# A change to a kernel

A Trainium2 kernel in raw Bass. Each change is traced through the code before it is run; then its result is given, and at the end why.

## The inputs

From the reference program:

~~~python
kernel_name = 'mk_adaln_ffn_d2_seqx_r4_a31d63'
~~~

The reference program's inputs, by name, type and shape:

~~~text
x: float32 [32, 64, 1024]
itok_B_0_15: int32 [32]
L0_cond_weights: float32 [16, 64, 64]
L0_ffn_w12: float32 [2048, 1024]
L0_ffn_b12: float32 [2048]
L0_ffn_w3: float32 [1024, 1024]
L0_ffn_b3: float32 [1024]
L1_cond_W: float32 [1024, 1024]
L1_cond_lora_A: float32 [16, 1024, 16]
L1_cond_lora_B: float32 [16, 16, 1024]
L1_ffn_W_org: float32 [1024, 1024]
L1_ffn_lora_down: float32 [8, 1024, 64]
L1_ffn_lora_up: float32 [8, 64, 1024]
L1_ffn_lora_keys: float32 [8, 128]
L1_ffn_Wq: float32 [128, 1024]
~~~

## The kernel

This version passes the check below. Parts that the changes do not touch are left out, as marked.

~~~python
from contextlib import ExitStack
import concourse.bass as bass
from concourse import mybir
from concourse.alu_op_type import AluOpType as ALU
F32 = mybir.dt.float32
F32R = mybir.dt.float32r
I32 = mybir.dt.int32
ACT = mybir.ActivationFunctionType
AX_X = mybir.AxisListType.X
P = 128
B, S, D = 32, 64, 1024
K = D // P
HALVES = 2
TOK = B * S // HALVES
TN = 512
TILES = TOK // TN
BT = TN // S
BH = TOK // S
PAIRS = BH // 2
RANK = 16
E, ER = 8, 64
KE = E * ER // P
NCOND = 16
COND = 0
UPGATE = COND + PAIRS
DOWN = UPGATE + 2 * K
LORA_A = DOWN + K
LINEAR = LORA_A + TILES
EXPERT_IN = LINEAR + K
FINAL = EXPERT_IN + KE
UNITS = FINAL + K + K // 2
USES = UNITS // 2
LOADS = USES - 1
BANK_USES = [22, 22, 21, 21, 2, 2]
FULLS = [22, 4, 21, 0, 1]
USE_UPGATE, USE_DOWN, USE_LINEAR, USE_EXPERT = 0, 8, 12, 16
USE_FINAL = [18, 18, 17, 17]
EXPERT_BANK = [0, 2, 4, 0]
EXPERT_USE = [16, 16, 1, 17]
EXPERT_FILL = [17, 17, 1, 18]
FINAL_FILL = [19, 1, 18]
KEY = 128
SCORE_SCALE = 1.0 / (S * KEY ** 0.5)
USE_XR = 0
def build(nc, x_pairs, x_t, idx, cond_w, w_upgate, b_upgate, w_down, b_down,
          w_linear, lora_a, lora_b, w_org, exp_in, exp_out, keys_t, wq_t, out_t):
    with ExitStack() as ctx:
        def sb(name, shape, dt=F32):
            return ctx.enter_context(nc.sbuf_tensor(name, shape, dt))
        def sem(name):
            return ctx.enter_context(nc.semaphore(name))
        even_hi, even_lo = sb("even_hi", [P, K, TOK], F32R), sb("even_lo", [P, K, TOK], F32R)
# ... lines 53 to 56 left out
        bs = inner[:, :, 1, 0:2 * TILES * P].rearrange("p h (s t m) -> p h s t m", s=2, t=TILES)
        w_hi, w_lo = sb("w_hi", [P, 2, K, P], F32R), sb("w_lo", [P, 2, K, P], F32R)
        w_raw = sb("w_raw", [P, 2, K * P])
        gathered = sb("gathered", [P, TILES, D])
        mix = sb("mix", [P, PAIRS, 2, P], F32R)
        work = sb("work", [P, 4, TN])
        idx_sb = sb("idx_sb", [1, B + BH], I32)
        b_up_sb = sb("b_up_sb", [P, 2 * K])
# ... lines 65 to 73 left out
        coef_rows = sb("coef_rows", [BH, E, ER])
        coef = sb("coef", [P, KE, BH])
        banks = ctx.enter_context(nc.psum_tensor("banks", [P, 8, TN], F32))
        mixed = [banks[:, 4:8, :].rearrange("p a (c m) -> p (a c) m", m=2 * P),
                 banks[:, 0:4, :].rearrange("p a (c m) -> p (a c) m", m=2 * P)]
        h_sum = [work[:, 2 * j:2 * j + 2, :].rearrange("p a (c m) -> p (a c) m", m=P) for j in range(2)]
        router = banks[:, 7, :]
        small_loaded = sem("small_loaded")
        idx_loaded = sem("idx_loaded")
        mix_zeroed = sem("mix_zeroed")
        consts_made = sem("consts_made")
        raw_loaded = [sem(f"raw_loaded{s}") for s in range(2)]
        a_gathered = [sem(f"a_gathered{s}") for s in range(2)]
        w_hi_done = [sem(f"w_hi_done{s}") for s in range(2)]
        w_ready = [sem(f"w_ready{s}") for s in range(2)]
        unit_done = [sem(f"unit_done{s}") for s in range(2)]
        cond_gathered = sem("cond_gathered")
        cond_begun = sem("cond_begun")
        mix_hi_done = sem("mix_hi_done")
        mix_ready = sem("mix_ready")
        b_gathered = sem("b_gathered")
        b_hi_done = sem("b_hi_done")
        b_split = sem("b_split")
        wq_loaded = sem("wq_loaded")
        mixed_copied = sem("mixed_copied")
        h_hi_done = sem("h_hi_done")
        h_ready = [sem(f"h_ready{j}") for j in range(2)]
        mixed_free = [sem(f"mixed_free{j}") for j in range(2)]
        bank_full = [sem(f"bank_full{b}") for b in range(5)]
        bank_free = [sem(f"bank_free{b}") for b in range(6)]
        gated_hi_done = [sem(f"gated_hi_done{t}") for t in range(TILES)]
# ... lines 105 to 113 left out
        q_full = sem("q_full")
# ... lines 115 to 125 left out
        stored = [sem(f"stored{b}") for b in range(4)]
        passed = sem("passed")
        FIRST = 1
        def start_from_one(eng, semaphores):
            for semaphore in semaphores:
                eng.sem_inc(semaphore, FIRST)
        def wait_alone(eng, semaphore, count):
            eng.wait_ge(semaphore, count)
            eng.sem_inc(passed, 1)
        def use(h, u):
            return h * USES + u
        def load_count(h, pair, gather_seen):
            return h * LOADS + pair + 1 - gather_seen
        def tok(t):
            return slice(t * TN, (t + 1) * TN)
        def wait_group(eng, h, b, s, fills, pair):
            if b % 2 == 0:
                eng.wait_ge(bank_full[b], h * FULLS[b] + fills)
            else:
                eng.wait_ge(unit_done[s], FIRST + use(h, pair) + 1)
        def in_order(unit):
            return unit.rearrange("p k m -> p (k m)")
        def as_gathered(raw):
            return raw.rearrange("p (b k r) -> p b k r", k=K, r=RANK)
        def of_gather(unit):
            return unit.rearrange("p k (b r) -> p b k r", r=RANK)
        def chunk(buf, k, t):
            return buf[:, bass.ds(k, 1), tok(t)].rearrange("p a n -> p (a n)")
        def gather_mixing(eng, half, js, semaphore):
            with eng.Fori(0, PAIRS) as pair:
                for j in js:
                    v = eng.value_load(idx_sb[0:1, bass.ds(half * BH + pair * 2 + j, 1)],
                                       min_val=0, max_val=NCOND - 1)
                    eng.dma_start(gathered[j * S:(j + 1) * S, 0, bass.ds(pair * S, S)],
                                  cond_w[v]).then_inc(semaphore, 16)
        def sync_engine(sp):
            sp.dma_start(idx_sb[:, 0:B], idx).then_inc(idx_loaded, 16)
            sp.dma_start(idx_sb[:, B:B + BH], idx[:, 0:BH]).then_inc(idx_loaded, 16)
            def load(h, pair, s, src, seen):
                sp.wait_ge(w_ready[s], FIRST + use(h, pair))
                sp.dma_start(w_raw[:, s, :], src).then_inc(raw_loaded[s], 16)
            def half(h):
                with sp.Fori(0, PAIRS // 2) as i:
                    for s in range(2):
                        load(h, COND // 2 + i, s, x_pairs[h * PAIRS + i * 2 + s], 0)
                with sp.Fori(0, K) as m:
                    for s in range(2):
                        load(h, UPGATE // 2 + m, s, w_upgate[m * 2 + s], 0)
                with sp.Fori(0, K // 2) as i:
                    for s in range(2):
                        load(h, DOWN // 2 + i, s, w_down[i * 2 + s], 0)
                sp.wait_ge(idx_loaded, 32)
                for t in range(TILES):
                    wait_alone(sp, w_ready[t], FIRST + use(h, LORA_A // 2))
                    with sp.Fori(0, BT) as b:
                        v = sp.value_load(idx_sb[0:1, bass.ds(h * BH + t * BT + b, 1)],
                                          min_val=0, max_val=NCOND - 1)
                        sp.dma_start(w_raw[:, t, bass.ds(b * P, P)], lora_a[v]).then_inc(a_gathered[t], 16)
                with sp.Fori(0, K // 2) as i:
                    for s in range(2):
                        load(h, LINEAR // 2 + i, s, w_linear[i * 2 + s], 1)
                for s in range(2):
                    load(h, EXPERT_IN // 2, s, exp_in[s], 1)
                sp.wait_ge(b_split, FIRST + (h + 1) * K)
                sp.dma_start(gathered[:, 0, :], wq_t).then_inc(wq_loaded, 16)
                for s in range(2):
                    load(h, EXPERT_IN // 2 + 1, s, exp_in[2 + s], 1)
                with sp.Fori(0, 2) as q:
                    srcs = [w_org[q * 4], w_org[q * 4 + 1], exp_out[q * 2],
                            w_org[q * 4 + 2], w_org[q * 4 + 3], exp_out[q * 2 + 1]]
                    for j, src in enumerate(srcs):
                        load(h, FINAL // 2 + q * 3 + j // 2, j % 2, src, 1)
            with sp.Fori(0, HALVES) as h:
                half(h)
            load(HALVES, 0, 0, x_pairs[0], 0)
        def pool_engine(pool):
            start_from_one(pool, stored)
            pool.wait_ge(idx_loaded, 32)
            gather_mixing(pool, 0, (1,), cond_gathered)
            for dst, src in ((b_up_sb, b_upgate), (b_dn_sb, b_down), (keys_sb, keys_t)):
                pool.dma_start(dst[:, :], src).then_inc(small_loaded, 16)
            pool.memset(mask[:, :], 1.0).then_inc(consts_made, 1)
            pool.memset(ident[:, :], 0.0).then_inc(consts_made, 1)
            pool.wait_ge(consts_made, 2)
            pool.affine_select(out=mask[:, :], in_=mask[:, :], compare_op=ALU.is_ge, fill=0.0, base=0,
                               pattern=[[-RANK, BT]], channel_multiplier=1).then_inc(consts_made, 1)
            pool.wait_ge(consts_made, 3)
            pool.affine_select(out=mask[:, :], in_=mask[:, :], compare_op=ALU.is_ge, fill=0.0, base=RANK - 1,
                               pattern=[[RANK, BT]], channel_multiplier=-1).then_inc(consts_made, 1)
            pool.affine_select(out=ident[:, :], in_=ident[:, :], compare_op=ALU.not_equal, fill=1.0, base=0,
                               pattern=[[-1, BH]], channel_multiplier=1).then_inc(consts_made, 1)
            def load_xres(h, n, t):
                pool.dma_start(work[:, t, :], x_t[n, :, bass.ds(h * TOK + t * TN, TN)]).then_inc(
                    xres_loaded[t], 16)
            def half(h):
                wait_alone(pool, mix_ready, 2 * h + 2)
                wait_alone(pool, b_split, FIRST + h * K)
                for b in range(BH):
                    v = pool.value_load(idx_sb[0:1, bass.ds(h * BH + b, 1)], min_val=0, max_val=NCOND - 1)
                    r = (b % BT) * RANK
                    pool.dma_start(gathered[r:r + RANK, b // BT, :], lora_b[v]).then_inc(b_gathered, 16)
                for t in range(TILES):
                    pool.wait_ge(bank_free[2 + t], FIRST + h * BANK_USES[2] + USE_DOWN)
                    load_xres(h, 0, t)
                with pool.Fori(0, K // 2 - 1) as i:
                    for j in range(2):
                        for t in range(TILES):
                            b = 2 * j + t
                            pool.wait_ge(bank_free[b], FIRST + h * BANK_USES[b] + USE_DOWN + i + 1)
                            load_xres(h, i * 2 + j + 1, t)
                for t in range(TILES):
                    pool.wait_ge(bank_free[t], FIRST + h * BANK_USES[t] + USE_DOWN + K // 2)
                    load_xres(h, K - 1, t)
                wait_alone(pool, q_full, FIRST + h + 1)
                gather_mixing(pool, h + 1, (0, 1), cond_gathered)
                with pool.Fori(0, K // 2) as i:
                    for b in range(4):
                        pool.wait_ge(out_ready[b], h * (K // 2) + i + 1)
                        pool.dma_start(out_t[i * 2 + b // 2, :, bass.ds(h * TOK + (b % 2) * TN, TN)],
                                       work[:, b, :]).then_inc(out_stored[b], 16)
                    for b in range(4):
                        pool.wait_ge(out_stored[b], (h * (K // 2) + i + 1) * 16)
                        pool.sem_inc(stored[b], 1)
            with pool.Fori(0, HALVES) as h:
                half(h)
        def tensor_engine(pe):
            start_from_one(pe, unit_done + [q_full])
            def product(out, stat_hi, stat_lo, mov_hi, mov_lo, start, stop):
                pe.matmul(out, stat_hi, mov_hi, start=start, stop=False)
                pe.matmul(out, stat_hi, mov_lo, start=False, stop=False)
                return pe.matmul(out, stat_lo, mov_hi, start=False, stop=stop)
            def chunks(b, s, hi, lo, t, count=K, tile0=0, start=True, stop=True, last_wait=None):
                for k in range(count):
                    if k == count - 1 and last_wait is not None:
                        last_wait()
                    last = product(banks[:, b, :], w_hi[:, s, tile0 + k, :], w_lo[:, s, tile0 + k, :],
                                   hi[:, k, tok(t)], lo[:, k, tok(t)],
                                   start and k == 0, stop and k == count - 1)
                return last
            def half(h):
                wait_alone(pe, mix_ready, 2 * h + 2)
                with pe.Fori(0, PAIRS // 2) as i:
                    for j in range(2):
                        pe.wait_ge(w_ready[j], FIRST + use(h, COND // 2 + i) + 1)
                        pe.wait_ge(mixed_free[j], FIRST + h * (PAIRS // 2) + i)
                        if j == 1:
                            pe.wait_ge(bank_free[3], FIRST + h * BANK_USES[3])
                        both = mix[:, bass.ds(i * 2 + j, 1), :, :].rearrange("p a h m -> p (a h m)")
                        for c in range(K):
                            pe.matmul(mixed[j][:, c, :], w_hi[:, j, c, :], both, start=True, stop=False)
                            last = pe.matmul(mixed[j][:, c, :], w_lo[:, j, c, :], both, start=False, stop=True)
                        last.then_inc(unit_done[j], 1)
                for j in range(2):
                    wait_alone(pe, h_ready[j], FIRST + (h + 1) * (PAIRS // 2))
                with pe.Fori(0, K) as m:
                    for s in range(2):
                        pe.wait_ge(w_ready[s], FIRST + use(h, UPGATE // 2 + m) + 1)
                        for t in range(TILES):
                            b = 2 * s + t
                            pe.wait_ge(bank_free[b], FIRST + h * BANK_USES[b] + USE_UPGATE + m)
                            chunks(b, s, even_hi, even_lo, t).then_inc(unit_done[s] if t else bank_full[b], 1)
                with pe.Fori(0, K // 2) as i:
                    for s in range(2):
                        pe.wait_ge(w_ready[s], FIRST + use(h, DOWN // 2 + i) + 1)
                        for t in range(TILES):
                            b = 2 * s + t
                            pe.wait_ge(bank_free[b], FIRST + h * BANK_USES[b] + USE_DOWN + i)
                            pe.wait_ge(gated_ready[t], h * K + K - 1)
                            chunks(b, s, odd_hi, odd_lo, t,
                                   last_wait=lambda: pe.wait_ge(gated_ready[t], h * K + K),
                                   ).then_inc(unit_done[s] if t else bank_full[b], 1)
                for t in range(TILES):
                    pe.wait_ge(w_ready[t], FIRST + use(h, LORA_A // 2) + 1)
                    pe.wait_ge(x1_ready[t], h * K + K - 1)
                    chunks(4 + t, t, even_hi, even_lo, t,
                           last_wait=lambda: pe.wait_ge(x1_ready[t], h * K + K),
                           ).then_inc(unit_done[t], 1)
                with pe.Fori(0, K // 2) as i:
                    for s in range(2):
                        pe.wait_ge(w_ready[s], FIRST + use(h, LINEAR // 2 + i) + 1)
                        for t in range(TILES):
                            b = 2 * s + t
                            pe.wait_ge(bank_free[b], FIRST + h * BANK_USES[b] + USE_LINEAR + i)
                            chunks(b, s, even_hi, even_lo, t, stop=False)
                            pe.wait_ge(xr_ready[t], h + 1)
                            product(banks[:, b, :], bs[:, 0, s, t], bs[:, 1, s, t], xr[:, 0, tok(t)],
                                    xr[:, 1, tok(t)], False, True).then_inc(unit_done[s] if t else bank_full[b], 1)
                for e in range(KE):
# ... lines 314 to 328 left out
                    if e == 0:
                        pe.wait_ge(wq_loaded, (h + 1) * 16)
                        for k in range(K):
                            last = pe.matmul(router[:, 0:BH], gathered[:, 0, k * P:(k + 1) * P],
                                             y_sum[:, k, :], start=(k == 0), stop=(k == K - 1))
                        last.then_inc(q_full, 1)
                    if e == 1:
                        pe.wait_ge(rows_done, h + 1)
                        pe.wait_ge(consts_made, 5)
                        for k in range(KE):
                            rows = coef_rows[:, 2 * k:2 * k + 2, :].rearrange("b e r -> b (e r)")
                            last = pe.matmul(router[:, 64 + k * BH:64 + (k + 1) * BH], rows, ident[:, :],
                                             start=True, stop=True)
                        last.then_inc(coef_full, 1)
                with pe.Fori(0, 2) as q:
                    for j in range(6):
                        s = j % 2
                        pe.wait_ge(w_ready[s], FIRST + use(h, FINAL // 2 + q * 3 + j // 2) + 1)
                        if j % 3 < 2:
                            for t in range(TILES):
                                b = 2 * (j % 3) + t
                                pe.wait_ge(bank_free[b], FIRST + h * BANK_USES[b] + USE_FINAL[b] + q * 2 + j // 3)
                                last = chunks(b, s, odd_hi, odd_lo, t, stop=False)
                            if t == TILES - 1:
                                last.then_inc(unit_done[s], 1)
                        else:
                            for b in range(4):
                                pe.wait_ge(g_ready[b % 2], (h + 1) * KE)
                                last = chunks(b, s, g_hi, g_lo, b % 2, count=KE, tile0=KE * (b // 2),
                                              start=False)
                                last.then_inc(unit_done[s] if b == 3 else bank_full[b], 1)
            with pe.Fori(0, HALVES) as h:
                half(h)
        def scalar_engine(act):
            def split(h, pair, s, seen=0, gather=False):
                if gather:
                    act.wait_ge(a_gathered[s], (h + 1) * BT * 16)
                else:
                    act.wait_ge(raw_loaded[s], load_count(h, pair, seen) * 16)
                act.wait_ge(unit_done[s], FIRST + use(h, pair))
                raw, hi = w_raw[:, s, :], w_hi[:, s, :, :]
                act.copy(of_gather(hi) if gather else in_order(hi), as_gathered(raw) if gather else raw
                         ).then_inc(w_hi_done[s], 1)
            def split_mixing():
                for j in range(2):
                    r = slice(j * S, (j + 1) * S)
                    act.copy(mix[r, :, 0, r], gathered[r, 0, 0:PAIRS * S].rearrange("p (a d) -> p a d", a=PAIRS)
                             ).then_inc(mix_hi_done, 1)
            def half(h):
                for b in range(4):
                    wait_alone(act, stored[b], FIRST + h * (K // 2))
                act.wait_ge(bank_free[3], FIRST + h * BANK_USES[3])
                with act.Fori(0, PAIRS // 2) as i:
                    for j in range(2):
                        split(h, COND // 2 + i + j, 1 - j)
                        act.wait_ge(unit_done[j], FIRST + use(h, COND // 2 + i) + 1)
                        act.wait_ge(h_ready[j], FIRST + h * (PAIRS // 2) + i)
                        act.copy(h_sum[j], mixed[j][:, :, 0:P]).then_inc(mixed_copied, 1)
                    for j in range(2):
                        act.wait_ge(mixed_free[j], FIRST + h * (PAIRS // 2) + i + 1)
                        act.copy(even_hi[:, :, bass.ds((i * 2 + j) * P, P)], h_sum[j]).then_inc(h_hi_done, 1)
                act.wait_ge(small_loaded, 48)
                with act.Fori(0, K) as m:
                    split(h, UPGATE // 2 + m, 1)
                    for t in range(TILES):
                        wait_group(act, h, t, 0, USE_UPGATE + m + 1, UPGATE // 2 + m)
                        act.sem_inc(passed, 1)
                        act.activation(work[:, t, :], banks[:, t, :], ACT.Silu,
                                       bias=b_up_sb[:, bass.ds(m, 1)]).then_inc(bank_free[t], 1)
                    split(h, UPGATE // 2 + m + 1, 0)
                    for t in range(TILES):
                        act.wait_ge(bank_free[2 + t], FIRST + h * BANK_USES[2] + USE_UPGATE + m + 1)
                        act.copy(chunk(odd_hi, m, t),
                                 work[:, 2 + t, :]).then_inc(gated_hi_done[t], 1)
                def down(i, last):
                    for s in range(2):
                        if s == 0:
                            split(h, DOWN // 2 + i, 1)
                        else:
                            split(h, DOWN // 2 + i + 1, 0, gather=last)
                        for t in range(TILES):
                            b = 2 * s + t
                            act.wait_ge(bank_free[b], FIRST + h * BANK_USES[b] + USE_DOWN + i + 1)
                            act.copy(chunk(even_hi, i * 2 + s, t),
                                     work[:, 2 + t, :]).then_inc(x1_hi_done[t], 1)
                with act.Fori(0, K // 2 - 1) as i:
                    down(i, False)
                down(K // 2 - 1, True)
                def split_linear(pair, s, n):
                    act.wait_ge(unit_done[s], FIRST + use(h, pair))
                    act.copy(bs[:, 0, s], gathered[:, :, bass.ds(n * P, P)]).then_inc(b_hi_done, 1)
                    split(h, pair, s, seen=1)
# ... lines 421 to 427 left out
                def linear(i, last):
                    for s in range(2):
# ... lines 430 to 435 left out
                        for t in range(TILES):
                            b = 2 * s + t
                            wait_group(act, h, b, s, USE_LINEAR + i + 1, LINEAR // 2 + i)
                            act.copy(chunk(odd_hi, i * 2 + s, t),
                                     banks[:, b, :]).then_inc(y_hi_done[t], 1)
                with act.Fori(0, K // 2 - 1) as i:
                    linear(i, False)
# ... lines 443 to 448 left out
                def expert_hi(e):
                    for t in range(TILES):
                        b = EXPERT_BANK[e] + t
                        act.wait_ge(bank_free[b], FIRST + h * BANK_USES[b] + EXPERT_USE[e] + 1)
                        act.copy(g_hi[:, e, tok(t)], work[:, 2 + t, :]).then_inc(g_hi_done[t], 1)
                expert_hi(0)
                split(h, EXPERT_IN // 2 + 1, 1, seen=1)
                expert_hi(1)
                split(h, FINAL // 2, 0, seen=1)
                expert_hi(2)
                expert_hi(3)
                act.wait_ge(cond_gathered, (PAIRS + (h + 1) * BH) * 16)
                split_mixing()
                with act.Fori(0, 2) as q:
                    for j in range(1, 7):
                        split(h, FINAL // 2 + q * 3 + j // 2, j % 2, seen=1)
            act.wait_ge(idx_loaded, 32)
            gather_mixing(act, 0, (0,), cond_begun)
            split(0, 0, 0)
            act.wait_ge(mix_zeroed, 1)
            act.wait_ge(cond_begun, PAIRS * 16)
            act.wait_ge(cond_gathered, PAIRS * 16)
            split_mixing()
            with act.Fori(0, HALVES) as h:
                half(h)
        def vector_engine(dve):
            start_from_one(dve, w_ready + [b_split] + mixed_free + h_ready + bank_free)
            def lo(out, value, hi):
                return dve.tensor_tensor(out, value, hi.bitcast(F32), ALU.subtract)
            def split(h, pair, s, gather=False):
                dve.wait_ge(w_hi_done[s], use(h, pair) + 1)
                view, raw = (of_gather, as_gathered(w_raw[:, s, :])) if gather else (in_order, w_raw[:, s, :])
                lo(view(w_lo[:, s, :, :]), raw, view(w_hi[:, s, :, :])).then_inc(w_ready[s], 1)
            dve.memset(mix[:, :, :, :].bitcast(F32), 0.0).then_inc(mix_zeroed, 1)
            dve.wait_ge(mix_zeroed, 1)
            def split_mixing(half):
                for j in range(2):
                    dve.wait_ge(mix_hi_done, 2 * half + j + 1)
                    r = slice(j * S, (j + 1) * S)
                    lo(mix[r, :, 1, r], gathered[r, 0, 0:PAIRS * S].rearrange("p (a d) -> p a d", a=PAIRS),
                       mix[r, :, 0, r]).then_inc(mix_ready, 1)
            def half(h):
                with dve.Fori(0, PAIRS // 2) as i:
                    for j in range(2):
                        split(h, COND // 2 + i + j, 1 - j)
                        dve.wait_ge(mixed_copied, h * PAIRS + i * 2 + j + 1)
                        dve.tensor_tensor(h_sum[j], h_sum[j], mixed[j][:, :, P:2 * P], ALU.add
                                          ).then_inc(mixed_free[j], 1)
                    for j in range(2):
                        dve.wait_ge(h_hi_done, h * PAIRS + i * 2 + j + 1)
                        cols = bass.ds((i * 2 + j) * P, P)
                        lo(even_lo[:, :, cols], h_sum[j], even_hi[:, :, cols]).then_inc(h_ready[j], 1)
                dve.wait_ge(small_loaded, 48)
                with dve.Fori(0, K) as m:
                    split(h, UPGATE // 2 + m, 1)
                    split(h, UPGATE // 2 + m + 1, 0)
                    for t in range(TILES):
                        dve.wait_ge(bank_free[t], FIRST + h * BANK_USES[t] + USE_UPGATE + m + 1)
                        wait_group(dve, h, 2 + t, 1, USE_UPGATE + m + 1, UPGATE // 2 + m)
                        dve.scalar_tensor_tensor(out=work[:, 2 + t, :], in0=banks[:, 2 + t, :],
                                                 scalar=b_up_sb[:, bass.ds(m + K, 1)], in1=work[:, t, :],
                                                 op0=ALU.add, op1=ALU.mult).then_inc(bank_free[2 + t], 1)
                        dve.wait_ge(gated_hi_done[t], h * K + m + 1)
                        lo(chunk(odd_lo, m, t), work[:, 2 + t, :], chunk(odd_hi, m, t)).then_inc(
                            gated_ready[t], 1)
                def down(i, last):
                    for s in range(2):
                        split(h, DOWN // 2 + i + s, 1 - s, gather=last and s == 1)
                        for t in range(TILES):
# ... lines 518 to 520 left out
                            dve.scalar_tensor_tensor(out=work[:, 2 + t, :], in0=banks[:, b, :],
                                                     scalar=b_dn_sb[:, bass.ds(n, 1)], in1=work[:, t, :],
                                                     op0=ALU.add, op1=ALU.add).then_inc(bank_free[b], 1)
                            dve.wait_ge(x1_hi_done[t], h * K + n + 1)
                            lo(chunk(even_lo, n, t), work[:, 2 + t, :], chunk(even_hi, n, t)).then_inc(
                                x1_ready[t], 1)
                with dve.Fori(0, K // 2 - 1) as i:
                    down(i, False)
                down(K // 2 - 1, True)
                def split_linear(pair, s, n):
                    dve.wait_ge(b_hi_done, h * K + n + 1)
                    lo(bs[:, 1, s], gathered[:, :, bass.ds(n * P, P)], bs[:, 0, s]).then_inc(b_split, 1)
                    split(h, pair, s)
# ... lines 534 to 578 left out
                dve.tensor_copy(coef[:, :, :].rearrange("p k b -> p (k b)"),
                                router[:, 64:64 + KE * BH]).then_inc(coef_ready, 1)
                dve.wait_ge(coef_ready, h + 1)
                def expert(e):
                    for t in range(TILES):
                        b = EXPERT_BANK[e] + t
                        wait_group(dve, h, b, e % 2, EXPERT_FILL[e], EXPERT_IN // 2 + e // 2)
                        dve.tensor_tensor(work[:, 2 + t, :].rearrange("p (b n) -> p b n", n=S),
                                          banks[:, b, :].rearrange("p (b n) -> p b n", n=S),
                                          coef[:, e, t * BT:(t + 1) * BT].unsqueeze(2).to_broadcast([P, BT, S]),
                                          ALU.mult).then_inc(bank_free[b], 1)
                        dve.wait_ge(g_hi_done[t], h * KE + e + 1)
                        lo(g_lo[:, e, tok(t)], work[:, 2 + t, :], g_hi[:, e, tok(t)]).then_inc(g_ready[t], 1)
                expert(0)
                split(h, EXPERT_IN // 2 + 1, 1)
                expert(1)
                split(h, FINAL // 2, 0)
                expert(2)
                expert(3)
                split_mixing(h + 1)
                with dve.Fori(0, 2) as q:
                    for j in range(6):
                        split(h, FINAL // 2 + q * 3 + (j + 1) // 2, (j + 1) % 2)
                        if j % 3 < 2:
                            continue
                        for b in range(4):
# ... lines 605 to 608 left out
                            else:
                                dve.wait_ge(unit_done[j % 2], FIRST + use(h, FINAL // 2 + q * 3 + j // 2) + 1)
                            dve.wait_ge(stored[b], FIRST + h * (K // 2) + i)
                            dve.tensor_tensor(work[:, b, :], banks[:, b, :], chunk(even_hi, n, t).bitcast(F32),
                                              ALU.add).then_inc(bank_free[b], 1)
                            dve.wait_ge(bank_free[b], FIRST + h * BANK_USES[b] + USE_FINAL[b] + i + 1)
                            dve.tensor_tensor(work[:, b, :], work[:, b, :], chunk(even_lo, n, t).bitcast(F32),
                                              ALU.add).then_inc(out_ready[b], 1)
            split(0, 0, 0)
            split_mixing(0)
            with dve.Fori(0, HALVES) as h:
                half(h)
        with nc.Block() as block:
            @block.sync
            def _(sp):
                sync_engine(sp)
            @block.gpsimd
            def _(pool):
                pool_engine(pool)
            @block.tensor
            def _(pe):
                tensor_engine(pe)
            @block.scalar
            def _(act):
                scalar_engine(act)
            @block.vector
            def _(dve):
                vector_engine(dve)
def kernel(x, itok_B_0_15, L0_cond_weights, L0_ffn_w12, L0_ffn_b12, L0_ffn_w3, L0_ffn_b3,
# ... lines 638 to 642 left out
    def units(w):
        w = np.asarray(w)
        n = w.shape[1] // P
        return w.reshape(-1, P, n, P).transpose(2, 1, 0, 3).reshape(n, P, -1)
# ... lines 647 to 673 left out
    args = {name: nc.dram_tensor(name + "_in", a.shape, mybir.dt.from_np(a.dtype), kind="ExternalInput").ap()
            for name, a in ins.items()}
    out_t = nc.dram_tensor("out_t", (K, P, B * S), F32, kind="ExternalOutput").ap()
# ... lines 677 to 681 left out
~~~

## The check

Each version is built for the chip and then run in the instruction-level simulator with its race detector on. The run must end, and the outputs must be finite and agree with the reference within bounds. A version can fail by a data race, a semaphore race, a deadlock, NaN or inf, wrong values, a read of memory that it has not written, or a refusal by the build. The simulator fills memory that was never written with NaN and refuses most reads of bytes that still belong to an earlier tile.

## Change 1, to the kernel above

~~~diff
--- before.py
+++ after.py
@@ -21,8 +21,8 @@
 E, ER = 8, 64
 KE = E * ER // P
 NCOND = 16
-COND = 0
-UPGATE = COND + PAIRS
+SHARE = 6
+UPGATE = 0
 DOWN = UPGATE + 2 * K
 LORA_A = DOWN + K
 LINEAR = LORA_A + TILES
@@ -57,8 +57,10 @@
         bs = inner[:, :, 1, 0:2 * TILES * P].rearrange("p h (s t m) -> p h s t m", s=2, t=TILES)
         w_hi, w_lo = sb("w_hi", [P, 2, K, P], F32R), sb("w_lo", [P, 2, K, P], F32R)
         w_raw = sb("w_raw", [P, 2, K * P])
+        x_raw = sb("x_raw", [P, 2, K * P])
         gathered = sb("gathered", [P, TILES, D])
-        mix = sb("mix", [P, PAIRS, 2, P], F32R)
+        x_slots = [x_raw[:, 0, :], x_raw[:, 1, :], gathered[:, 0, :], gathered[:, 1, :]]
+        mix = sb("mix", [P, PAIRS, P])
         work = sb("work", [P, 4, TN])
         idx_sb = sb("idx_sb", [1, B + BH], I32)
         b_up_sb = sb("b_up_sb", [P, 2 * K])
@@ -74,31 +76,27 @@
         coef_rows = sb("coef_rows", [BH, E, ER])
         coef = sb("coef", [P, KE, BH])
         banks = ctx.enter_context(nc.psum_tensor("banks", [P, 8, TN], F32))
-        mixed = [banks[:, 4:8, :].rearrange("p a (c m) -> p (a c) m", m=2 * P),
-                 banks[:, 0:4, :].rearrange("p a (c m) -> p (a c) m", m=2 * P)]
-        h_sum = [work[:, 2 * j:2 * j + 2, :].rearrange("p a (c m) -> p (a c) m", m=P) for j in range(2)]
+        mixed = [banks[:, 4 + 2 * j:6 + 2 * j, :].rearrange("p a (c m) -> p (a c) m", m=P) for j in range(2)]
         router = banks[:, 7, :]
         small_loaded = sem("small_loaded")
         idx_loaded = sem("idx_loaded")
         mix_zeroed = sem("mix_zeroed")
         consts_made = sem("consts_made")
         raw_loaded = [sem(f"raw_loaded{s}") for s in range(2)]
+        x_loaded = [sem(f"x_loaded{c}") for c in range(4)]
         a_gathered = [sem(f"a_gathered{s}") for s in range(2)]
         w_hi_done = [sem(f"w_hi_done{s}") for s in range(2)]
         w_ready = [sem(f"w_ready{s}") for s in range(2)]
         unit_done = [sem(f"unit_done{s}") for s in range(2)]
         cond_gathered = sem("cond_gathered")
         cond_begun = sem("cond_begun")
-        mix_hi_done = sem("mix_hi_done")
-        mix_ready = sem("mix_ready")
         b_gathered = sem("b_gathered")
         b_hi_done = sem("b_hi_done")
         b_split = sem("b_split")
         wq_loaded = sem("wq_loaded")
-        mixed_copied = sem("mixed_copied")
+        mixed_full = [sem(f"mixed_full{j}") for j in range(2)]
         h_hi_done = sem("h_hi_done")
         h_ready = [sem(f"h_ready{j}") for j in range(2)]
-        mixed_free = [sem(f"mixed_free{j}") for j in range(2)]
         bank_full = [sem(f"bank_full{b}") for b in range(5)]
         bank_free = [sem(f"bank_free{b}") for b in range(6)]
         gated_hi_done = [sem(f"gated_hi_done{t}") for t in range(TILES)]
@@ -151,23 +149,30 @@
             return unit.rearrange("p k (b r) -> p b k r", r=RANK)
         def chunk(buf, k, t):
             return buf[:, bass.ds(k, 1), tok(t)].rearrange("p a n -> p (a n)")
-        def gather_mixing(eng, half, js, semaphore):
-            with eng.Fori(0, PAIRS) as pair:
+        def gather_mixing(eng, half, js, semaphore, pairs=(0, PAIRS)):
+            with eng.Fori(*pairs) as pair:
                 for j in js:
                     v = eng.value_load(idx_sb[0:1, bass.ds(half * BH + pair * 2 + j, 1)],
                                        min_val=0, max_val=NCOND - 1)
-                    eng.dma_start(gathered[j * S:(j + 1) * S, 0, bass.ds(pair * S, S)],
+                    r = slice(j * S, (j + 1) * S)
+                    eng.dma_start(mix[r, bass.ds(pair, 1), r].rearrange("p a m -> p (a m)"),
                                   cond_w[v]).then_inc(semaphore, 16)
         def sync_engine(sp):
             sp.dma_start(idx_sb[:, 0:B], idx).then_inc(idx_loaded, 16)
             sp.dma_start(idx_sb[:, B:B + BH], idx[:, 0:BH]).then_inc(idx_loaded, 16)
+            sp.wait_ge(idx_loaded, 32)
+            sp.wait_ge(mix_zeroed, 1)
+            gather_mixing(sp, 0, (0, 1), cond_begun, (SHARE, PAIRS))
             def load(h, pair, s, src, seen):
                 sp.wait_ge(w_ready[s], FIRST + use(h, pair))
                 sp.dma_start(w_raw[:, s, :], src).then_inc(raw_loaded[s], 16)
             def half(h):
-                with sp.Fori(0, PAIRS // 2) as i:
-                    for s in range(2):
-                        load(h, COND // 2 + i, s, x_pairs[h * PAIRS + i * 2 + s], 0)
+                wait_alone(sp, q_full, FIRST + h)
+                wait_alone(sp, b_split, FIRST + h * K)
+                with sp.Fori(0, PAIRS // 4) as q:
+                    for c in range(4):
+                        sp.wait_ge(mixed_full[c % 2], FIRST + h * (PAIRS // 2) + q * (1 + c // 2))
+                        sp.dma_start(x_slots[c], x_pairs[h * PAIRS + q * 4 + c]).then_inc(x_loaded[c], 16)
                 with sp.Fori(0, K) as m:
                     for s in range(2):
                         load(h, UPGATE // 2 + m, s, w_upgate[m * 2 + s], 0)
@@ -197,11 +202,12 @@
                         load(h, FINAL // 2 + q * 3 + j // 2, j % 2, src, 1)
             with sp.Fori(0, HALVES) as h:
                 half(h)
-            load(HALVES, 0, 0, x_pairs[0], 0)
+            load(HALVES, 0, 0, w_upgate[0], 0)
         def pool_engine(pool):
             start_from_one(pool, stored)
             pool.wait_ge(idx_loaded, 32)
-            gather_mixing(pool, 0, (1,), cond_gathered)
+            pool.wait_ge(mix_zeroed, 1)
+            gather_mixing(pool, 0, (1,), cond_gathered, (0, SHARE))
             for dst, src in ((b_up_sb, b_upgate), (b_dn_sb, b_down), (keys_sb, keys_t)):
                 pool.dma_start(dst[:, :], src).then_inc(small_loaded, 16)
             pool.memset(mask[:, :], 1.0).then_inc(consts_made, 1)
@@ -218,12 +224,13 @@
                 pool.dma_start(work[:, t, :], x_t[n, :, bass.ds(h * TOK + t * TN, TN)]).then_inc(
                     xres_loaded[t], 16)
             def half(h):
-                wait_alone(pool, mix_ready, 2 * h + 2)
-                wait_alone(pool, b_split, FIRST + h * K)
+                for j in range(2):
+                    wait_alone(pool, mixed_full[j], FIRST + (h + 1) * (PAIRS // 2))
                 for b in range(BH):
                     v = pool.value_load(idx_sb[0:1, bass.ds(h * BH + b, 1)], min_val=0, max_val=NCOND - 1)
                     r = (b % BT) * RANK
                     pool.dma_start(gathered[r:r + RANK, b // BT, :], lora_b[v]).then_inc(b_gathered, 16)
+                gather_mixing(pool, h + 1, (0, 1), cond_gathered)
                 for t in range(TILES):
                     pool.wait_ge(bank_free[2 + t], FIRST + h * BANK_USES[2] + USE_DOWN)
                     load_xres(h, 0, t)
@@ -236,8 +243,6 @@
                 for t in range(TILES):
                     pool.wait_ge(bank_free[t], FIRST + h * BANK_USES[t] + USE_DOWN + K // 2)
                     load_xres(h, K - 1, t)
-                wait_alone(pool, q_full, FIRST + h + 1)
-                gather_mixing(pool, h + 1, (0, 1), cond_gathered)
                 with pool.Fori(0, K // 2) as i:
                     for b in range(4):
                         pool.wait_ge(out_ready[b], h * (K // 2) + i + 1)
@@ -249,7 +254,7 @@
             with pool.Fori(0, HALVES) as h:
                 half(h)
         def tensor_engine(pe):
-            start_from_one(pe, unit_done + [q_full])
+            start_from_one(pe, unit_done + mixed_full + [q_full])
             def product(out, stat_hi, stat_lo, mov_hi, mov_lo, start, stop):
                 pe.matmul(out, stat_hi, mov_hi, start=start, stop=False)
                 pe.matmul(out, stat_hi, mov_lo, start=False, stop=False)
@@ -263,25 +268,24 @@
                                    start and k == 0, stop and k == count - 1)
                 return last
             def half(h):
-                wait_alone(pe, mix_ready, 2 * h + 2)
-                with pe.Fori(0, PAIRS // 2) as i:
-                    for j in range(2):
-                        pe.wait_ge(w_ready[j], FIRST + use(h, COND // 2 + i) + 1)
-                        pe.wait_ge(mixed_free[j], FIRST + h * (PAIRS // 2) + i)
-                        if j == 1:
-                            pe.wait_ge(bank_free[3], FIRST + h * BANK_USES[3])
-                        both = mix[:, bass.ds(i * 2 + j, 1), :, :].rearrange("p a h m -> p (a h m)")
-                        for c in range(K):
-                            pe.matmul(mixed[j][:, c, :], w_hi[:, j, c, :], both, start=True, stop=False)
-                            last = pe.matmul(mixed[j][:, c, :], w_lo[:, j, c, :], both, start=False, stop=True)
-                        last.then_inc(unit_done[j], 1)
-                for j in range(2):
-                    wait_alone(pe, h_ready[j], FIRST + (h + 1) * (PAIRS // 2))
+                pe.wait_ge(cond_gathered, (h * BH + SHARE) * 16)
+                with pe.Fori(0, PAIRS // 4) as q:
+                    for c in range(4):
+                        j, i = c % 2, q * 2 + c // 2
+                        pe.wait_ge(x_loaded[c], (h * (PAIRS // 4) + q + 1) * 16)
+                        pe.wait_ge(h_ready[j], FIRST + h * (PAIRS // 2) + i)
+                        matrix = mix[:, bass.ds(q * 4 + c, 1), :].rearrange("p a m -> p (a m)")
+                        for k in range(K):
+                            last = pe.matmul(mixed[j][:, k, :], x_slots[c][:, k * P:(k + 1) * P], matrix,
+                                             start=True, stop=True)
+                        last.then_inc(mixed_full[j], 1)
                 with pe.Fori(0, K) as m:
                     for s in range(2):
                         pe.wait_ge(w_ready[s], FIRST + use(h, UPGATE // 2 + m) + 1)
                         for t in range(TILES):
                             b = 2 * s + t
+                            for j in range(2):
+                                pe.wait_ge(h_ready[j], FIRST + h * (PAIRS // 2) + (t + 1) * (PAIRS // 4))
                             pe.wait_ge(bank_free[b], FIRST + h * BANK_USES[b] + USE_UPGATE + m)
                             chunks(b, s, even_hi, even_lo, t).then_inc(unit_done[s] if t else bank_full[b], 1)
                 with pe.Fori(0, K // 2) as i:
@@ -357,36 +361,28 @@
                                 last = chunks(b, s, g_hi, g_lo, b % 2, count=KE, tile0=KE * (b // 2),
                                               start=False)
                                 last.then_inc(unit_done[s] if b == 3 else bank_full[b], 1)
+            pe.wait_ge(cond_begun, (2 * PAIRS - SHARE) * 16)
             with pe.Fori(0, HALVES) as h:
                 half(h)
         def scalar_engine(act):
             def split(h, pair, s, seen=0, gather=False):
+                raw = w_raw[:, s, :]
                 if gather:
                     act.wait_ge(a_gathered[s], (h + 1) * BT * 16)
                 else:
                     act.wait_ge(raw_loaded[s], load_count(h, pair, seen) * 16)
                 act.wait_ge(unit_done[s], FIRST + use(h, pair))
-                raw, hi = w_raw[:, s, :], w_hi[:, s, :, :]
+                hi = w_hi[:, s, :, :]
                 act.copy(of_gather(hi) if gather else in_order(hi), as_gathered(raw) if gather else raw
                          ).then_inc(w_hi_done[s], 1)
-            def split_mixing():
-                for j in range(2):
-                    r = slice(j * S, (j + 1) * S)
-                    act.copy(mix[r, :, 0, r], gathered[r, 0, 0:PAIRS * S].rearrange("p (a d) -> p a d", a=PAIRS)
-                             ).then_inc(mix_hi_done, 1)
             def half(h):
-                for b in range(4):
-                    wait_alone(act, stored[b], FIRST + h * (K // 2))
                 act.wait_ge(bank_free[3], FIRST + h * BANK_USES[3])
                 with act.Fori(0, PAIRS // 2) as i:
                     for j in range(2):
-                        split(h, COND // 2 + i + j, 1 - j)
-                        act.wait_ge(unit_done[j], FIRST + use(h, COND // 2 + i) + 1)
-                        act.wait_ge(h_ready[j], FIRST + h * (PAIRS // 2) + i)
-                        act.copy(h_sum[j], mixed[j][:, :, 0:P]).then_inc(mixed_copied, 1)
-                    for j in range(2):
-                        act.wait_ge(mixed_free[j], FIRST + h * (PAIRS // 2) + i + 1)
-                        act.copy(even_hi[:, :, bass.ds((i * 2 + j) * P, P)], h_sum[j]).then_inc(h_hi_done, 1)
+                        act.wait_ge(mixed_full[j], FIRST + h * (PAIRS // 2) + i + 1)
+                        act.copy(even_hi[:, :, bass.ds((i * 2 + j) * P, P)], mixed[j]).then_inc(h_hi_done, 1)
+                for t in range(TILES):
+                    act.wait_ge(stored[t], FIRST + h * (K // 2))
                 act.wait_ge(small_loaded, 48)
                 with act.Fori(0, K) as m:
                     split(h, UPGATE // 2 + m, 1)
@@ -457,47 +453,33 @@
                 split(h, FINAL // 2, 0, seen=1)
                 expert_hi(2)
                 expert_hi(3)
-                act.wait_ge(cond_gathered, (PAIRS + (h + 1) * BH) * 16)
-                split_mixing()
                 with act.Fori(0, 2) as q:
                     for j in range(1, 7):
                         split(h, FINAL // 2 + q * 3 + j // 2, j % 2, seen=1)
             act.wait_ge(idx_loaded, 32)
-            gather_mixing(act, 0, (0,), cond_begun)
+            act.wait_ge(mix_zeroed, 1)
+            gather_mixing(act, 0, (0,), cond_begun, (0, SHARE))
             split(0, 0, 0)
-            act.wait_ge(mix_zeroed, 1)
-            act.wait_ge(cond_begun, PAIRS * 16)
-            act.wait_ge(cond_gathered, PAIRS * 16)
-            split_mixing()
             with act.Fori(0, HALVES) as h:
                 half(h)
         def vector_engine(dve):
-            start_from_one(dve, w_ready + [b_split] + mixed_free + h_ready + bank_free)
+            start_from_one(dve, w_ready + [b_split] + h_ready + bank_free)
             def lo(out, value, hi):
                 return dve.tensor_tensor(out, value, hi.bitcast(F32), ALU.subtract)
             def split(h, pair, s, gather=False):
                 dve.wait_ge(w_hi_done[s], use(h, pair) + 1)
-                view, raw = (of_gather, as_gathered(w_raw[:, s, :])) if gather else (in_order, w_raw[:, s, :])
+                raw = w_raw[:, s, :]
+                view, raw = (of_gather, as_gathered(raw)) if gather else (in_order, raw)
                 lo(view(w_lo[:, s, :, :]), raw, view(w_hi[:, s, :, :])).then_inc(w_ready[s], 1)
-            dve.memset(mix[:, :, :, :].bitcast(F32), 0.0).then_inc(mix_zeroed, 1)
-            dve.wait_ge(mix_zeroed, 1)
-            def split_mixing(half):
-                for j in range(2):
-                    dve.wait_ge(mix_hi_done, 2 * half + j + 1)
-                    r = slice(j * S, (j + 1) * S)
-                    lo(mix[r, :, 1, r], gathered[r, 0, 0:PAIRS * S].rearrange("p (a d) -> p a d", a=PAIRS),
-                       mix[r, :, 0, r]).then_inc(mix_ready, 1)
+            dve.memset(mix[:, :, :], 0.0).then_inc(mix_zeroed, 1)
             def half(h):
                 with dve.Fori(0, PAIRS // 2) as i:
                     for j in range(2):
-                        split(h, COND // 2 + i + j, 1 - j)
-                        dve.wait_ge(mixed_copied, h * PAIRS + i * 2 + j + 1)
-                        dve.tensor_tensor(h_sum[j], h_sum[j], mixed[j][:, :, P:2 * P], ALU.add
-                                          ).then_inc(mixed_free[j], 1)
-                    for j in range(2):
                         dve.wait_ge(h_hi_done, h * PAIRS + i * 2 + j + 1)
                         cols = bass.ds((i * 2 + j) * P, P)
-                        lo(even_lo[:, :, cols], h_sum[j], even_hi[:, :, cols]).then_inc(h_ready[j], 1)
+                        lo(even_lo[:, :, cols], mixed[j], even_hi[:, :, cols]).then_inc(h_ready[j], 1)
+                for t in range(TILES):
+                    dve.wait_ge(stored[2 + t], FIRST + h * (K // 2))
                 dve.wait_ge(small_loaded, 48)
                 with dve.Fori(0, K) as m:
                     split(h, UPGATE // 2 + m, 1)
@@ -595,7 +577,6 @@
                 split(h, FINAL // 2, 0)
                 expert(2)
                 expert(3)
-                split_mixing(h + 1)
                 with dve.Fori(0, 2) as q:
                     for j in range(6):
                         split(h, FINAL // 2 + q * 3 + (j + 1) // 2, (j + 1) % 2)
@@ -615,7 +596,6 @@
                             dve.tensor_tensor(work[:, b, :], work[:, b, :], chunk(even_lo, n, t).bitcast(F32),
                                               ALU.add).then_inc(out_ready[b], 1)
             split(0, 0, 0)
-            split_mixing(0)
             with dve.Fori(0, HALVES) as h:
                 half(h)
         with nc.Block() as block:
~~~

### Trace

1. Hunks in order.
- Constants: COND goes, SHARE=6, UPGATE=0. With K=8, PAIRS=8, KE=4, TILES=2: DOWN=16, LORA_A=24, LINEAR=26, EXPERT_IN=34, FINAL=38, UNITS=50, USES=25, LOADS=24.
- SBUF: new `x_raw`; `x_slots` aliases `x_raw` and `gathered`; `mix` becomes F32 [P, 8, 128].
- PSUM: `mixed[0]` is banks 4-5, `mixed[1]` banks 6-7; `h_sum` goes. Semaphores `x_loaded`, `mixed_full` in; `mix_hi_done`, `mix_ready`, `mixed_copied`, `mixed_free` out.
- `gather_mixing` writes straight into `mix`, over a range of pairs.
- Sync: gathers pairs 6-7; in each half loads x through four slots, then the weights; the last load is `w_upgate[0]`.
- Pool: gathers pairs 0-5 for j=1; lora_b waits on `mixed_full`; the next half's mixing gather moves earlier.
- Tensor: plain F32 mixing over four slots; `h_ready` waits in the up-gate loop; `cond_begun` wait up front.
- Scalar: copies `mixed` to `even_hi`; `stored` waits move and shrink to two; the final mixing split goes; `split(0, 0, 0)` stays before the halves.
- Vector: `lo` straight from `mixed`; `stored[2 + t]` waits; mixing splits go; `split(0, 0, 0)` stays.

2. Space. `x_raw` adds 2·1024·4 = 8192 bytes per partition and `mix` falls from 8192 to 4096, so the growth is 4096. Several allocations are in the omitted lines, so no total can be formed; nothing printed shows a refusal.

3. Shapes and legality. `mixed[j]` is two banks of 512 columns, seen as 8×128. Each matmul writes one 128-column chunk, inside one bank: k=0..3 in the first, k=4..7 in the second. Both operands are F32, stationary [128,128] and moving [128,128]. Each chunk is a single `start=True, stop=True` matmul, so a later one clearing the bank's bits harms no sum (the Trainium skill's page "PSUM — Partial Sum Buffer" says bits are cleared, not data). The gather destination `mix[r, ds(pair,1), r]` is 64 partitions by 64 elements, inside the tensor. Closed.

4. Is `mix` initialised and fully gathered before its first read? Vector memsets it and raises `mix_zeroed`. Sync, Pool and Scalar all wait `mix_zeroed, 1` before their gathers. `cond_begun` gets 2 pairs × 2 = 4 DMAs from Sync and 6 from Scalar: 10·16 = 160, which is the waited `(2 * PAIRS - SHARE) * 16 = (16-6)*16 = 160`. `cond_gathered` gets 6·16 = 96 from Pool, and Tensor waits 96 at h=0. Both waits need the whole sum so far, so no partial mixture can pass, unless a later gather adds to `cond_gathered` early; Pool's next gather waits for `mixed_full` ≥ 5, after Tensor's reads. Closed.

5. Slot reuse on Sync. The wait is `mixed_full[c % 2] >= FIRST + h * 4 + q * (1 + c // 2)`.
- h=0, q=0: all four need 1, set by `start_from_one`. Four loads go out.
- q=1, c=0 needs `mixed_full[0]` ≥ 2; c=1 needs `mixed_full[1]` ≥ 2; c=2 needs `mixed_full[0]` ≥ 3; c=3 needs `mixed_full[1]` ≥ 3.
Slot 0 is consumed by the first j=0 group and slot 2 by the second, so the counts protect the slots properly. Overwriting is ruled out, but these waits sit on the same queue as the weight loads that follow, so progress needs a trace.

6. Tensor at h=0. c=0: j=0, i=0, `h_ready[0]` ≥ 1 holds; the matmuls run and `mixed_full[0]` becomes 2. c=1: `mixed_full[1]` becomes 2. c=2: j=0, i = 0·2+1 = 1, so `pe.wait_ge(h_ready[j], FIRST + h * (PAIRS // 2) + i)` needs `h_ready[0]` ≥ 2. Who raises it? Only Vector, in `lo(even_lo[:, :, cols], mixed[j], ...).then_inc(h_ready[j], 1)`, inside `half(h)`.

7. Does Vector reach `half(0)`? Before it stands `split(0, 0, 0)`, whose first line is `dve.wait_ge(w_hi_done[s], use(h, pair) + 1)`, so `w_hi_done[0]` ≥ 1. That is raised by Scalar's `split`. Scalar also calls `split(0, 0, 0)` before its halves: `act.wait_ge(raw_loaded[s], load_count(h, pair, seen) * 16)` with load_count(0,0,0) = 0·24+0+1-0 = 1, so `raw_loaded[0]` ≥ 16. Unlike `unit_done`, `raw_loaded` has no head start among the printed `start_from_one` calls.

8. Who raises `raw_loaded[0]`? Only Sync's `load`. The first such call at h=0 is in `with sp.Fori(0, K) as m`, after the x loop. Sync must therefore leave the x loop first. At q=1 it passes c=0 and c=1 (both counters are 2) and stops at c=2, needing `mixed_full[0]` ≥ 3. That third value comes from Tensor's c=2 group, which waits for `h_ready[0]` ≥ 2.

The circle: Sync (c=2, `mixed_full[0]` ≥ 3) → Tensor (c=2, `h_ready[0]` ≥ 2) → Vector (`split(0,0,0)`, `w_hi_done[0]` ≥ 1) → Scalar (`split(0,0,0)`, `raw_loaded[0]` ≥ 16) → Sync's first weight load, behind the x loop. Each stream is in order, so none can step past its wait.

9. Could anything loosen it? Formerly unit 0 was an x pair and its load was Sync's first in the half, so the preliminary split fitted. Now use 0 is `w_upgate[0]`, loaded after x. The omitted lines of `scalar_engine` and `vector_engine` lie inside `half` and `linear`; the preliminary calls and the whole Sync engine are printed. Pool raises none of the four counters.

10. The same shape recurs at the half boundary. The last split, j=6, q=1, is pair 19+3+3 = 25 = USES, the next half's use 0. Scalar and Vector wait there for the weight behind the next x loop, while Tensor's c=2 needs `h_ready[0]` ≥ 6 from the next half. It would stop there also.

11. Anything met earlier? Up to the stop, the actions are Sync's two `idx_sb` loads, the gathers, the memset, six x loads (four, then slots 0 and 1 again after their matmuls), two matmul groups in banks 4-7, and Pool's small loads and masks. Reload of slot 0 follows `mixed_full[0]` = 2, after its reader. No other engine touches banks 4-7 by then. No race appears. `gathered` as slots 2 and 3 has no earlier user at h=0.

12. Weighing. The circle of steps 6 to 8 is certain on every schedule and comes in the first half, before any output is stored. Space cannot be summed and is the only rival for an earlier failure. The forecast is a deadlock, with Sync held at its seventh x load.

Verdict before the run: it deadlocks (chance of passing: 3 in 100).

### Result

The version deadlocked.

~~~text
DeadlockException: Deadlock detected!
simulate(): machine quiescent with 6 timeline(s) still parked — deadlock:
  Core 0: ACT waits for SP, SP waits for PE, PE waits for DVE, DVE waits for ACT.
  The program has branches, so an instruction said to be still to come may never run.
  Core 0: ACT is stuck at I-2306 (EventSemaphore, just before kernel.py:376): raw_loaded0 (Sem104) is 0 and must be >= 16. SP I-199 (DMACopy, kernel.py:168) would add 16, but comes 10 instructions after I-3596, where SP is stuck; 8 more instructions would add to it.
  Core 0: SP is stuck at I-3596 (FusedRegOps, just before kernel.py:175): mixed_full0 (Sem124) is 2 and must be >= 3. PE I-1105 (Matmult, kernel.py:279) adds 1 on each pass of its loop, and PE is stuck in that loop at I-3705; 1 more instruction would add to it.
  Core 0: PE is stuck at I-3705 (FusedRegOps, just before kernel.py:279): h_ready0 (Sem127) is 1 and must be >= 2. DVE I-2870 (TensorTensor, kernel.py:468) would add 1, but comes 8 instructions after I-2850, where DVE is stuck.
  Core 0: DVE is stuck at I-2850 (TensorTensor, kernel.py:468): w_hi_done0 (Sem112) is 0 and must be >= 1. ACT I-2307 (TensorCopy, kernel.py:376) would add 1, but comes 2 instructions after I-2306, where ACT is stuck; 11 more instructions would add to it.
  Core 0: PL is stuck at I-519 (EventSemaphore, just before kernel.py:230): mixed_full0 (Sem124) is 2 and must be >= 5. PE I-1105 (Matmult, kernel.py:279) adds 1 on each pass of its loop, and PE is stuck in that loop at I-3705; 1 more instruction would add to it.
~~~

## Trying a fix

Steps 7 and 8 found this circle, and step 10 its repeat at the half boundary. ACT lacks 16 on `raw_loaded0`, SP 3 on `mixed_full0`, PE 2 on `h_ready0`, DVE 1 on `w_hi_done0`. Sync must issue slot 0's unit 0 before each x loop, keeping slot order.

~~~diff
--- before.py
+++ after.py
@@ -168,4 +168,5 @@
                 sp.dma_start(w_raw[:, s, :], src).then_inc(raw_loaded[s], 16)
             def half(h):
+                load(h, UPGATE // 2, 0, w_upgate[0], 0)
                 wait_alone(sp, q_full, FIRST + h)
                 wait_alone(sp, b_split, FIRST + h * K)
@@ -174,7 +175,8 @@
                         sp.wait_ge(mixed_full[c % 2], FIRST + h * (PAIRS // 2) + q * (1 + c // 2))
                         sp.dma_start(x_slots[c], x_pairs[h * PAIRS + q * 4 + c]).then_inc(x_loaded[c], 16)
-                with sp.Fori(0, K) as m:
-                    for s in range(2):
-                        load(h, UPGATE // 2 + m, s, w_upgate[m * 2 + s], 0)
+                with sp.Fori(0, K - 1) as m:
+                    load(h, UPGATE // 2 + m, 1, w_upgate[m * 2 + 1], 0)
+                    load(h, UPGATE // 2 + m + 1, 0, w_upgate[m * 2 + 2], 0)
+                load(h, UPGATE // 2 + K - 1, 1, w_upgate[2 * K - 1], 0)
                 with sp.Fori(0, K // 2) as i:
                     for s in range(2):
~~~

Unit 0 now needs only `w_ready[0]` at 1, or 26 at the boundary, both reachable without the next x loop. Each half still issues eight up-gate loads per slot, so `load_count` and the closing load stay right, and the order s=1 of m, then s=0 of m+1 matches the splits. The remaining risk is a fault hidden behind the first stop, mostly at the half boundary; the printed waits on `gathered`, `mix` and banks 4 to 7 appear to cover it. Chance of passing: 84 in 100.

The patched version passed the check.

The run confirms that the early load in `half(h)` cures the circle in both halves, with the simulator and its race detector; the patched version was not run on a chip. Nothing of the change is undone. The patch adds one ordering: the second half's x loads now also stand behind `w_ready[0]` at 26. The counts listed before the patch are the values waited for: by the message SP has 2 of 3, PE 1 of 2 and DVE 0 of 1, so each of these is short by one. The run does not test the two hunks apart. The word "must" before the patch is too strong: another way to open the circle is to take the splits of use 0 in Scalar and Vector, the preliminary ones and the last one of a half, and place them behind the mixing loops of the half that uses the unit. That was not run.

## Why change 1 failed

The rule, from the code, is that an engine's stream cannot pass its own wait, so a load is only as early as every wait ahead of it in the issuing queue. Before the change, unit 0 was an x pair and its load was Sync's first in the half, which protected the preliminary splits. After it, use 0 is `w_upgate[0]`, and its load stands behind an x loop that needs `h_ready[0]` from Vector, while Vector and Scalar are still held at their splits of use 0. The Trainium skill's page "Debugging Trainium Hangs" names unsatisfiable semaphore waits as a cause of hangs, so a chip would stall too (not run).

The trace in hindsight. The forecast was right, and steps 6 to 8 decided it. Step 11's stop, six x loads and two tensor groups, fits the counters in the message.

Step 10's repeat at the half boundary recounts correctly: 19 + 3 + 3 = 25, and `h_ready[0]` at 1 + 4 + 1 = 6. The failing version did not reach it, since the first half stops first; the patched version removes it too, because the early load stands inside `half(h)`. Step 2 could form no space total because allocations are left out; the build went through, which settles that doubt.

To carry over. When a change alters which load is the first use of a buffer, check every wait that needs that load, whether it stands before a loop or at the end of the previous pass: follow the load's place in the issuing queue, and see whether any wait ahead of it depends, directly or through other engines, on work that comes after the waiting instruction in its own stream.
